# A change to a kernel

A Trainium2 kernel in raw Bass. Each change is traced through the code before it is run; then its result is given, and at the end why.

## The inputs

The reference program's inputs, by name, type and shape:

~~~text
x: float32 [32, 64, 128]
ctx_1024: float32 [32, 64, 128]
mask_BxS2_bf1: bool [32, 64]
L0_xattn_sa_wq: float32 [128, 1024]
L0_xattn_sa_bq: float32 [1024]
L0_xattn_sa_wk: float32 [128, 1024]
L0_xattn_sa_bk: float32 [1024]
L0_xattn_sa_wv: float32 [128, 1024]
L0_xattn_sa_bv: float32 [1024]
L0_xattn_sa_wo: float32 [1024, 128]
L0_xattn_sa_bo: float32 [128]
L0_xattn_ca_wq: float32 [128, 1024]
L0_xattn_ca_bq: float32 [1024]
L0_xattn_ca_wk: float32 [128, 1024]
L0_xattn_ca_bk: float32 [1024]
L0_xattn_ca_wv: float32 [128, 1024]
L0_xattn_ca_bv: float32 [1024]
L0_xattn_ca_wo: float32 [1024, 128]
L0_xattn_ca_bo: float32 [128]
L0_xattn_ffn_w1: float32 [128, 512]
L0_xattn_ffn_b1: float32 [512]
L0_xattn_ffn_w2: float32 [512, 128]
L0_xattn_ffn_b2: float32 [128]
L0_xattn_ln1_g: float32 [128]
L0_xattn_ln1_b: float32 [128]
L0_xattn_ln2_g: float32 [128]
L0_xattn_ln2_b: float32 [128]
L0_xattn_ln3_g: float32 [128]
L0_xattn_ln3_b: float32 [128]
L1_xattn_Wq: float32 [128, 1024]
L1_xattn_Wk: float32 [128, 1024]
L1_xattn_Wv: float32 [128, 1024]
L1_xattn_Wo: float32 [1024, 128]
L1_xattn_ln_gamma: float32 [128]
L1_xattn_ln_beta: float32 [128]
~~~

## The kernel

This version passes the check below. Parts that the changes do not touch are left out, as marked.

~~~python
from contextlib import ExitStack
import numpy as np
import concourse.bass as bass
from concourse import mybir
ALU = mybir.AluOpType
ACT = mybir.ActivationFunctionType
F32 = mybir.dt.float32
F32R = mybir.dt.float32r
BF16 = mybir.dt.bfloat16
AX_X = mybir.AxisListType.X
B, S, E = 32, 64, 128
H, D = 16, 64
PAIRS = H // 2
UNITS = B // 2
CU = 2
CT = CU * 128
LAYERS = 3
N = LAYERS * UNITS
# ... lines 19 to 23 left out
FIRST, END = -2, N + 2
def projected(u):
    g = u // 2 + 1
    return g if g < N // 2 else None
def ffn_chunk(u):
    g = (u - 5) // 2
    return g if u % 2 and UNITS // 2 <= g < UNITS else None
def attends(u):
    return 0 <= u < N
def turns(u):
    return 0 <= u - 1 < N
def finishes(u):
    return 0 <= u - 2 < N
def rotary(u):
    return projected(u) is not None and projected(u) * 2 // UNITS == 2
def split_heads(u):
    return 2 * UNITS <= u < N
def heads_in_ring(u):
    return finishes(u) and u >= 2 * UNITS
def turned_in(u):
    return projected(u + 1) if u % 2 else projected(u)
def turn_in_step(g):
    return 2 * g - 3 if by_head(2 * g - 2) else 2 * g - 2
def by_head(u):
    return attends(u) and rotary(u)
# ... lines 49 to 57 stand in the diff
    deferred = [("PP", j, "A") for j in range(2)] if defers(u - 1) else []
    result = [("Y", 0, "D")] if finishes(u) else []
    project = []
    if projected(u) is not None:
# ... lines 62 to 81 stand in the diff
    def before(self, u):
        return sum(len(self.events[v]) for v in range(FIRST, u))
    def at(self, u, *event):
        return self.before(u) + self.events[u].index(event) + 1
FILL = Tally(lambda u: [(n, j) for n, j, _ in fills(u)])
EMPTY_A = Tally(lambda u: [(n, j) for n, j, who in fills(u) if "A" in who])
EMPTY_D = Tally(lambda u: [(n, j) for n, j, who in fills(u) if "D" in who])
ALL_FILLS = [(u, n, j, who) for u in range(FIRST, END) for n, j, who in fills(u)]
# ... lines 90 to 112 stand in the diff
PSTEP = Tally(lambda u: residual_steps(u)
# ... lines 114 to 143 stand in the diff
    with ctx:
        def sb(name, shape, dt=F32):
            return ctx.enter_context(nc.sbuf_tensor(name, shape, dt))
        def psum(name):
            return ctx.enter_context(nc.psum_tensor(name, [128, 512], F32))
        def sem(name):
            return ctx.enter_context(nc.semaphore(name))
        X = sb("X", [128, UNITS, E])
# ... lines 152 to 167 left out
        bo, gain, shift_, b2 = across[:, 0:2, :], across[:, 2:6, :], across[:, 6:10, :], across[:, 10, :]
        bvwo = sb("bvwo", [128, 2, E])
        eye = sb("eye", [128, 128])
        eye_bf = sb("eye_bf", [128, 128], BF16)
# ... lines 172 to 174 left out
        fold = sb("fold", [128, 2 * 32], BF16)
        valid = sb("valid", [128, LAYERS, UNITS])
        rope = sb("rope", [128, 2, 4, S])
        qT = sb("qT", [128, 2, PAIRS, CT])
        kT = sb("kT", [128, 2, PAIRS, CT])
        vv = sb("vv", [128, 2, 2, PAIRS, D])
        probs = sb("probs", [128, 2, H, S])
        probsT = sb("probsT", [128, 2, 512])
# ... lines 183 to 190 stand in the diff
        zn = sb("zn", [128, E])
        stat = sb("stat", [128, 6])
        mv = sb("mv", [128, 2, 2])
        small = sb("small", [128, 3])
        minus_half = sb("minus_half", [128, 1])
# ... lines 196 to 203 left out
        fz = sb("fz", [128, 2, E])
        fstat = sb("fstat", [128, 2, 6])
        fmv = sb("fmv", [128, 2, 2])
        frstd = sb("frstd", [128, 2])
        ps_a = ctx.enter_context(nc.psum_tensor("ps_a", [128, 4, 512], F32))
# ... lines 209 to 218 left out
        first_loaded = sem("first_loaded")
# ... lines 220 to 223 left out
        setup_dve = sem("setup_dve")
        bvwo_done = sem("bvwo_done")
        bvwo_read = sem("bvwo_read")
        filled = sem("filled")
        act_emptied = sem("act_emptied")
        dve_emptied = sem("dve_emptied")
# ... lines 230 to 233 left out
        normed_rest = sem("normed_rest")
        weighted = sem("weighted")
        headed = sem("headed")
        dve_step = sem("dve_step")
        pool_step = sem("pool_step")
        repeated = sem("repeated")
        rotated = sem("rotated")
# ... lines 241 to 249 left out
        READY = 4
        FIRST_MASKED, FIRST_VALID, MASKED, FOLD = 2, 5, 7, 23
        VALID = {4: (0, slice(4, 10), 10), 5: (0, slice(10, 16), 13), 6: (1, slice(0, 8), 16), 7: (1, slice(8, 16), 19)}
        def parts_ready(layer, n):
            return layer + (2 if n == 0 else 1)
# ... lines 255 to 263 stand in the diff
            return x, (cT_hi[:, place, :, :], cT_lo[:, place, :, :]) if layer else x
        def by_unit(columns):
            return columns.rearrange("e (u t) -> e u t", u=CU)
        def turned(j):
            a, b = (turn[:, j % 2, k, :].rearrange("d (h t) -> d h t", h=2) for k in range(2))
            return a, b[:, ::-1, :]
# ... lines 270 to 276 left out
        def _(sp):
# ... lines 278 to 280 left out
            sp.dma_start(X[:, 0:CU, :], tokens[:, 0:CU, :]).then_inc(first_x_loaded, 16)
# ... lines 282 to 298 left out
            result = out.rearrange("(u b) s e -> (b s) u e", b=2)
            for u in range(1, END + 1):
# ... lines 301 to 309 left out
                if 2 * UNITS <= done < N:
                    if by_vector(u - 1):
                        sp.wait_ge(dve_step, VSTEP.at(u - 1, "out"))
                    else:
                        sp.wait_ge(pool_step, PSTEP.at(u - 1, "out", 0))
                    v = done % 2
                    sp.dma_start(result[:, done % UNITS:done % UNITS + 1, :], y_out[:, v:v + 1, :]).then_inc(stored[v], 16)
# ... lines 317 to 319 left out
        def _(pe):
# ... lines 321 to 324 left out
                return mm(dst, w[1], x[0], start=False, stop=True)
            def scores(u):
                par, v, layer = u // 2 % 2, u % 2, u // UNITS
                if by_head(u - 1):
# ... lines 329 to 336 stand in the diff
                if layer == 2:
                    if u == 2 * UNITS:
                        pe.wait_ge(setup_dve, FOLD)
                        pe.wait_ge(headed, HEADED.before(u))
                    for i in range(4):
                        for b in range(2):
                            of = slice(32 * i, 32 * i + 32)
# ... lines 344 to 346 left out
                    for quad in range(H // 4):
                        for half in range(2):
                            for i in range(4):
                                for b in range(2):
                                    t = (2 * v + b) * S
                                    of = slice(32 * i, 32 * i + 32)
# ... lines 353 to 357 left out
                for h in range(2):
                    for b in range(2):
                        of = slice(64 * h, 64 * h + 64)
# ... lines 361 to 363 left out
                for p in range(PAIRS):
                    for h in range(2):
                        for b in range(2):
                            t = (2 * v + b) * S
                            of = slice(64 * h, 64 * h + 64)
# ... lines 369 to 372 left out
            def weight_values(u):
# ... lines 374 to 382 left out
                for p in range(PAIRS):
                    for g in range(2):
                        for b in range(2):
                            c = g ^ b
                            of = slice(64 * g, 64 * g + 64)
                            q = 128 * (p % HALF) + 64 * b
                            before, last = last, mm(head_bank(u, b)[64 * c:64 * c + 64, 64 * p:64 * p + 64],
# ... lines 390 to 396 left out
            def out_of_bank(u, name, j):
                who = {(n, k): w for n, k, w in fills(u)}[name, j]
                if "A" in who:
                    pe.wait_ge(act_emptied, EMPTY_A.at(u, name, j))
                if "D" in who:
                    pe.wait_ge(dve_emptied, EMPTY_D.at(u, name, j))
            def bank_free(u, at):
                n = FILL.before(u) + at
                if n >= BANKS:
                    was_u, was_name, was_j, who = ALL_FILLS[n - BANKS]
                    if "A" in who:
                        pe.wait_ge(act_emptied, EMPTY_A.at(was_u, was_name, was_j))
                    if "D" in who:
                        pe.wait_ge(dve_emptied, EMPTY_D.at(was_u, was_name, was_j))
            def fill(u, at, name, j):
                bank = ring(u, at)
                bank_free(u, at)
                if name == "T":
                    g = turned_in(u)
                    layer, first = g * CU // UNITS, g * CU % UNITS
                    if layer == 0:
                        pe.wait_ge([first_x_loaded, second_x_loaded][g] if g < 2 else x_loaded, 16)
                    elif layer == 1:
# ... lines 420 to 426 stand in the diff
                        last = nc.tensor.transpose(bank[:, CT + 128 * k:CT + 128 * k + 128], C[:, first + k, :], eye[:, :])
                elif name == "V":
                    if j == 0 and u % UNITS == 0:
                        pe.wait_ge(w_ready[2], parts_ready(u // UNITS, 2))
# ... lines 431 to 433 left out
                    x = [s[:, u % 2, S * j:S * j + 2 * S] for s in inputs_of(g)[1]]
                    w = [s[:, :].rearrange("e (p h d) -> e p h d", h=2, d=D)[:, :, j, :] for s in (w_hi[2], w_lo[2])]
                    mm(bank[:, :], x[0], w[0], start=True, stop=False)
                    mm(bank[:, :], x[0], w[1], start=False, stop=False)
# ... lines 438 to 444 stand in the diff
                    for pp in range(HALF):
                        at_head = 2 * (HALF * j + pp)
                        last = nc.tensor.transpose(bank[:, 128 * pp:128 * pp + 128],
                                                   probs[:, unit % 2, at_head:at_head + 2, :].rearrange("q h k -> q (h k)"),
                                                   eye[:, :])
                elif name[0] in "QK":
# ... lines 451 to 453 left out
                    if j == 0:
                        pe.wait_ge(act_emptied, EMPTY_A.at(turn_in_step(g), "T", 0))
                        pe.wait_ge(dve_emptied, EMPTY_D.at(turn_in_step(g), "T", 0))
                        if g * CU % UNITS == 0:
                            pe.wait_ge(w_ready[n_w], parts_ready(g * CU // UNITS, n_w) - (1 if name == "Q" and g == 0 else 0))
                    if (name, j, g) == ("Q", 2, 0):
                        pe.wait_ge(w_ready[0], 2)
                    for k in range(2):
                        of = slice(256 * j + k, 256 * j + 256, 2) if name[1:] == "r" else slice(128 * (2 * j + k), 128 * (2 * j + k) + 128)
                        last = split_product(by_unit(bank[:, CT * k:CT * k + CT]),
# ... lines 464 to 470 stand in the diff
                    if u - 2 in (0, 2 * UNITS):
                        pe.wait_ge(wo_loaded, 32 if layer < 2 else 48)
                    for p in range(PAIRS):
                        last = mm(bank[:, 0:E], headsT[:, p, :, :].rearrange("r b q -> r (b q)"), wo[:, layer % 2, p, :],
                                  start=(p == 0), stop=(p == PAIRS - 1))
                elif name == "FT":
                    pe.wait_ge(pool_step, PSTEP.at(u - 2, "out", 0))
# ... lines 478 to 480 left out
                elif name == "F1":
                    if j == 0:
                        pe.wait_ge(setup_pool, W1_SPLIT)
                        pe.wait_ge(act_emptied, EMPTY_A.at(u, "FT", 0))
                        pe.wait_ge(dve_emptied, EMPTY_D.at(u, "FT", 0))
# ... lines 486 to 529 left out
        def _(act):
            def empty(u, at, name, j):
                bank = ring(u, at)
                act.wait_ge(filled, FILL.before(u) + at + 1)
                if name == "O":
                    ins = nc.scalar.activation(headsT[:, :, j, :], bank[:, :].rearrange("r (p q) -> r p q", q=S), ACT.Copy)
                elif name == "T":
                    g = turned_in(u)
                    for k, (hi, _) in enumerate(inputs_of(g)[:2 if g * CU // UNITS == 1 else 1]):
                        ins = nc.scalar.activation(hi[:, :, 0:2 * S], by_unit(bank[:, CT * k:CT * k + CT]), ACT.Copy)
                elif name == "FT":
                    ins = nc.scalar.activation(x2T_hi[:, :], bank[:, 0:CT], ACT.Copy)
                elif name == "V":
                    ins = nc.scalar.activation(vv[:, u % 2, j, :, :].rearrange("k p d -> k (p d)"), bank[:, :], ACT.Copy)
                elif name in ("P", "PP"):
                    ins = nc.scalar.activation(probsT[:, j, :], bank[:, :], ACT.Copy)
                elif name in ("Q", "K"):
                    g = projected(u)
                    to, bias = (qT, bq) if name == "Q" else (kT, bk)
                    for k in range(2):
                        p = 2 * j + k
                        ins = nc.scalar.activation(to[:, g % 2, p, :], bank[:, CT * k:CT * k + CT], ACT.Identity,
                                                   bias=bias[:, g * CU // UNITS, p:p + 1])
                elif name == "F1":
                    for k in range(2):
                        c = 2 * j + k
                        ins = nc.scalar.activation(hT[:, c, :], bank[:, CT * k:CT * k + CT], ACT.Relu,
# ... lines 557 to 563 left out
            def exponentials(u, j):
                if j == 0 and defers(u - 1):
                    act.wait_ge(filled, FILL.at(u, "PP", 1))
                if by_head(u):
                    act.wait_ge(dve_step, VSTEP.at(u, "max", 0) if split_heads(u) else VSTEP.at(u, "eighth"))
                    for n in range(8 * j, 8 * j + 8):
                        if split_heads(u):
                            scale, bank, k = 1.0, n % 4, n // 4
                            at = 4 * bank + k
                        else:
                            scale, bank, k = float(D) ** -0.5, n % 2, n // 2
                            at = PAIRS * bank + k
                        ins = nc.scalar.activation(probs[:, u % 2, n, :], ps_a[:, bank, 64 * k:64 * k + 64], ACT.Exp,
                                                   bias=top[:, at:at + 1], scale=scale)
                    ins.then_inc(exped, 1)
# ... lines 579 to 582 left out
                    nc.scalar.activation(p, p, ACT.Exp).then_inc(exped, 1)
                    return
                p = probs[:, u % 2, j::2, :]
                nc.scalar.activation(p, p, ACT.Exp, scale=float(D) ** -0.5).then_inc(exped, 1)
            def normalise_rest(u):
# ... lines 588 to 594 stand in the diff
                    return
                layer, n = new_weights(u, after_input)
                if (layer, n) == (0, 0):
                    act.wait_ge(half_loaded, 16)
                    nc.scalar.activation(w_hi[0][:, 0:H * D // 2], w_raw[0][:, 0:H * D // 2], ACT.Copy).then_inc(w_hi_ready[0], 1)
                    act.wait_ge(w_loaded[0], 16)
                    nc.scalar.activation(w_hi[0][:, H * D // 2:H * D], w_raw[0][:, H * D // 2:H * D], ACT.Copy)\
                      .then_inc(w_hi_ready[0], 1)
# ... lines 603 to 609 stand in the diff
                if u != FIRST:
# ... lines 611 to 618 stand in the diff
                    waiting = list(range(2))
                    for at, (name, j, who) in enumerate(fills(u)):
                        if "A" not in who:
                            continue
# ... lines 623 to 640 stand in the diff
                if finishes(u) and not heads_in_ring(u):
                    heads_out(u)
                if u == 1:
                    for layer in range(2):
                        act.wait_ge(bvwo_done, layer + 1)
# ... lines 646 to 651 stand in the diff
            def empty(u, at):
                name, j, _ = fills(u)[at]
# ... lines 654 to 662 stand in the diff
                    dve.wait_ge(filled, FILL.before(u) + at + 1)
                if name == "T":
                    g = turned_in(u)
                    for k, (hi, lo) in enumerate(inputs_of(g)[:2 if g * CU // UNITS == 1 else 1]):
                        ins = V.tensor_tensor(lo[:, :, 0:2 * S], by_unit(bank[:, CT * k:CT * k + CT]),
                                              hi[:, :, 0:2 * S].bitcast(F32), ALU.subtract)
                elif name == "FT":
                    ins = V.tensor_tensor(x2T_lo[:, :], bank[:, 0:CT], x2T_hi[:, :].bitcast(F32), ALU.subtract)
                elif name in ("Q", "K"):
                    g = projected(u)
                    to, bias = (qT, bq) if name == "Q" else (kT, bk)
                    for k in range(2):
                        p = 2 * j + k
                        ins = V.tensor_scalar(to[:, g % 2, p, :], bank[:, CT * k:CT * k + CT],
                                              bias[:, g * CU // UNITS, p:p + 1], None, ALU.add)
                elif name[1:] == "r":
                    ins = V.tensor_tensor(turn[:, j % 2, :, :].rearrange("d a (h b t) -> d a h b t", h=2, t=S),
                                          bank[:, None, :].broadcast_to([128, 2, 512])
                                          .rearrange("d a (h b t) -> d a h b t", h=2, t=S),
                                          rope[:, "QK".index(name[0]), :, None, :].broadcast_to([128, 4, 4, S])
# ... lines 683 to 689 stand in the diff
                elif name == "Y":
                    add, unit = res[:, None, :], (u - 2) % UNITS
                    if residual_steps(u):
                        dve.wait_ge(pool_step, PSTEP.at(u, "res"))
                    else:
                        dve.wait_ge(pool_step, PSTEP.at(u - 2, "out", 0))
# ... lines 696 to 712 stand in the diff
                    dve.wait_ge(dve_step, VSTEP.at(u, "stat"))
                    V.bn_aggr(mv[:, u % 2, :], stat[:, :]).then_inc(dve_step, 1)
                    if by_vector(u):
                        v = u % 2
                        dve.wait_ge(dve_step, VSTEP.at(u, "mv"))
                        dve.wait_ge(stored[v], (u - 2 - 2 * UNITS) // 2 * 16)
                        V.scalar_tensor_tensor(z[:, v, :], z[:, v, :], mv[:, v, 0:1], gain[:, 3, :],
                                               ALU.subtract, ALU.mult).then_inc(dve_step, 1)
                        dve.wait_ge(dve_step, VSTEP.at(u, "gain"))
# ... lines 722 to 732 stand in the diff
                    return ps_a[:, 2 * j:2 * j + 2, 0:256].rearrange("q m (f k) -> q m f k", k=S)
                return ps_a[:, j, :].rearrange("q (p k) -> q p k", k=S)
            def maximum(u, j):
                dve.wait_ge(scored, SCORED.at(u))
                if split_heads(u):
                    V.tensor_reduce(top[:, :].rearrange("q (m f) -> q m f", m=4),
                                    ps_a[:, :, 0:256].rearrange("q m (f k) -> q m f k", k=S), AX_X, ALU.max,
                                    negate=by_head(u)).then_inc(dve_step, 1)
                else:
                    V.tensor_reduce(top[:, PAIRS * j:PAIRS * j + PAIRS], score_heads(u, j), AX_X, ALU.max)\
                     .then_inc(dve_step, 1)
                    if by_head(u) and j == 1:
                        dve.wait_ge(dve_step, VSTEP.at(u, "max", 1))
                        V.tensor_scalar(top[:, :], top[:, :], -float(D) ** -0.5, None, ALU.mult).then_inc(dve_step, 1)
            def shift(u, j):
                if j == 0 and defers(u - 1):
                    dve.wait_ge(filled, FILL.at(u, "PP", 1))
                dve.wait_ge(dve_step, VSTEP.at(u, "max", 0 if split_heads(u) else j))
                if split_heads(u):
                    V.tensor_tensor(probs[:, u % 2, :, :].rearrange("q (f m) k -> q m f k", m=4)[:, 2 * j:2 * j + 2, :, :],
                                    score_heads(u, j),
                                    top[:, :].rearrange("q (m f) -> q m f", m=4)[:, 2 * j:2 * j + 2, :, None]
                                    .broadcast_to([128, 2, 4, S]), ALU.subtract).then_inc(shifted, 1)
                else:
                    V.tensor_tensor(probs[:, u % 2, j::2, :], score_heads(u, j),
                                    top[:, PAIRS * j:PAIRS * j + PAIRS, None].broadcast_to([128, PAIRS, S]), ALU.subtract)\
                     .then_inc(shifted, 1)
            def sums(u):
                beside_exponentials(u)
# ... lines 762 to 782 stand in the diff
                    return
                layer, n = new_weights(u, after_input)
                if (layer, n) == (0, 0):
                    for k in range(2):
                        half = slice(H * D // 2 * k, H * D // 2 * (k + 1))
# ... lines 788 to 794 left out
            def masks(units):
                V.tensor_scalar(mask[:, 1, units, :, :], mask_u8[:, units, :, :], -NEG, NEG, ALU.mult, ALU.add)\
                 .then_inc(setup_dve, 1)
            def causal_masks(units, ready):
                dve.wait_ge(setup_dve, ready)
                n = units.stop - units.start
                V.tensor_tensor(mask[:, 0, units, :, :].rearrange("q u b k -> q (u b) k"),
                                mask[:, 1, units, :, :].rearrange("q u b k -> q (u b) k"),
                                causal[:, None, :].broadcast_to([128, 2 * n, S]), ALU.min).then_inc(setup_dve, 1)
            def keys_at_all(kind, units, masked, count):
                dve.wait_ge(setup_dve, masked)
                for b in range(2):
                    of = slice(64 * b, 64 * b + 64)
                    V.tensor_reduce(valid[of, kind, units], mask[of, kind, units, b, :], AX_X, ALU.max).then_inc(setup_dve, 1)
                dve.wait_ge(setup_dve, count - 1)
                V.tensor_scalar(valid[:, kind, units], valid[:, kind, units], NEG / 2, None, ALU.is_gt).then_inc(setup_dve, 1)
                dve.wait_ge(setup_dve, count)
            def beside_exponentials(u):
                if u == 2:
                    masks(slice(READY, UNITS))
                elif u == 3:
                    causal_masks(slice(READY, UNITS), MASKED - 1)
# ... lines 817 to 822 stand in the diff
                masks(slice(0, READY))
                causal_masks(slice(0, READY), FIRST_MASKED - 1)
            V.memset(valid[:, 2, :], 1.0)
            for u in range(FIRST, END):
                if u == -1:
# ... lines 828 to 839 stand in the diff
                        shift(u, j)
# ... lines 841 to 847 stand in the diff
                        split_rest(u, j == 1)
                        if u == -2 and j == 1:
                            dve.wait_ge(first_loaded, 16)
                    else:
                        empty(u, j)
        @block.gpsimd
        def _(pool):
            G = nc.gpsimd
            def chain(u, *event):
                pool.wait_ge(pool_step, PSTEP.at(u, *event))
            def settled(u, *event):
                if PSTEP.at(u, *event) > 1:
                    pool.wait_ge(pool_step, PSTEP.at(u, *event) - 1)
            def repeat(u):
                pool.wait_ge(act_emptied, EMPTY_A.at(u, "T", 0))
                pool.wait_ge(dve_emptied, EMPTY_D.at(u, "T", 0))
                for part in inputs_of(projected(u))[1]:
                    last = G.tensor_copy(part[:, :, 2 * S:3 * S], part[:, :, 0:S].bitcast(F32))
                last.then_inc(repeated, 1)
            def rotate(u, groups):
# ... lines 868 to 874 stand in the diff
                    pool.wait_ge(dve_emptied, EMPTY_D.at(u - 1, "Y", 0))
                settled(u, "rbias")
                G.tensor_tensor(zn[:, :], bvwo[:, layer, :], valid[:, layer, unit:unit + 1].broadcast_to([128, E]), ALU.mult)\
                 .then_inc(pool_step, 1)
                chain(u, "rbias")
                G.tensor_tensor(zn[:, :], zn[:, :], bo[:, layer, :], ALU.add).then_inc(pool_step, 1)
                chain(u, "rbo")
                G.tensor_tensor(res[:, :], zn[:, :], X[:, unit, :], ALU.add).then_inc(pool_step, 1)
            def layer_norm(u, src, stats, dst, n, eps):
                tt = G.tensor_tensor
                settled(u, "eps", 0)
                tt(small[:, 0:1], stats[:, 1:2], epsilon[:, eps:eps + 1], ALU.add).then_inc(pool_step, 1)
                chain(u, "eps", 0)
                tt(small[:, 1:2], small[:, 0:1], minus_half[:, :], ALU.pow).then_inc(pool_step, 1)
# ... lines 889 to 891 left out
                tt(small[:, 2:3], stats[:, 0:1], small[:, 1:2], ALU.mult).then_inc(pool_step, 1)
                tt(zn[:, :], src, small[:, 1:2].broadcast_to([128, E]), ALU.mult).then_inc(pool_step, 1)
                chain(u, "scaled", 0)
                tt(zn[:, :], zn[:, :], small[:, 2:3].broadcast_to([128, E]), ALU.subtract).then_inc(pool_step, 1)
# ... lines 896 to 990 left out
~~~

## The check

Each version is built for the chip and then run in the instruction-level simulator with its race detector on. The run must end, and the outputs must be finite and agree with the reference within bounds. A version can fail by a data race, a semaphore race, a deadlock, NaN or inf, wrong values, a read of memory that it has not written, or a refusal by the build. The simulator fills memory that was never written with NaN and refuses most reads of bytes that still belong to an earlier tile. The race detector takes semaphore waits and drains, with what follows from them, as order. Queue order serves between TensorE's matmuls and transposes, except in the row-tile case below; on another engine it does not order a compute instruction's write after an earlier compute instruction's read, whatever the distance. It also counts as data races, when nothing orders them, two engines on one PSUM bank and 32-partition quadrant, reads included; two matmuls from different row tiles of one tiling mode into one bank and quadrant; and two Pool instructions in which different Q7 cores both read or both write the same 16 partitions, the cores being counted from each operand's start partition. A wait on an engine's compute instruction covers its earlier compute instructions. Most reads of SBUF or PSUM bytes last written under another tensor's name are refused, padding included.

## Change 1, to the kernel above

~~~diff
--- before.py
+++ after.py
@@ -49,9 +49,15 @@
 def defers(u):
     return by_head(u) and u > 2 * UNITS - 1
 def turned_by(u):
-    return "AA" if by_head(u) else "AD" if u >= N - 2 else "DD"
+    return "AA" if by_head(u) or u == N - 2 else "DA" if u > N - 2 else "DD"
+def rest_by_scalar(u):
+    return by_head(u) and by_head(u + 1)
+def gain_step(f):
+    return f + 1 if f >= 2 * UNITS - 3 else f
+def gained(u):
+    return next((f for f in (u - 1, u) if ffn_chunk(f) is not None and gain_step(f) == u), None)
 def fills(u):
-    heads = [("O", b, "A") for b in range(2)] if heads_in_ring(u) else []
+    heads = [("O", b, "D" if u == END - 1 and b else "A") for b in range(2)] if heads_in_ring(u) else []
     turn_in = [("T", 0, "AD")] if u % 2 == 0 and projected(u) is not None and not by_head(u) else []
     values = [("V", j, "A") for j in range(2)] if attends(u) else []
     probabilities = [("P", j, turned_by(u)[j]) for j in range(2)] if turns(u) and not defers(u) else []
@@ -62,20 +68,17 @@
         name = "K" if u % 2 else "Q"
         for j in range(4):
             project.append((name + "r", j, "D") if rotary(u) else (name, j, "AAAD"[j]))
-    late = u > 0 and u % UNITS == 0
-    early, late = ([], values) if late else (values, [])
     next_in = [("T", 0, "AD")] if u % 2 and by_head(u + 1) else []
     if by_head(u):
         ffn = [("FT", 0, "AD")], [("F1", 0, "A"), ("F1", 1, "A")], [("F2", 0, "D")]
         into, inside, outof = ffn if ffn_chunk(u) is not None else ([], [], [])
-        return deferred + into + project[:2] + heads + project[2:] + values + inside + result + probabilities + outof + next_in
+        return deferred + into + project[:2] + heads + project[2:] + values + inside + result + outof + probabilities + next_in
     if ffn_chunk(u) is not None:
-        return [("FT", 0, "AD")] + early + probabilities + project[:2] + [("F1", 0, "A"), ("F1", 1, "A")] + project[2:] \
-            + [("F2", 0, "D")] + result + late + next_in
+        return [("FT", 0, "AD")] + values + probabilities + [("F1", 0, "A"), ("F1", 1, "A")] + project + [("F2", 0, "D")] \
+            + result + next_in
     if u % 2:
-        return heads + early + probabilities + project + result
-    k = len(project) // 2
-    return deferred + heads + turn_in + early + probabilities + project[:k] + result + project[k:] + late
+        return heads + values + probabilities + project + result
+    return deferred + heads + turn_in + values + probabilities + project[:3] + result + project[3:]
 class Tally:
     def __init__(self, events):
         self.events = {u: [tuple(e) for e in events(u)] for u in range(FIRST, END)}
@@ -90,23 +93,26 @@
 SCORED = Tally(lambda u: [()] if attends(u) else [])
 SHIFTED = Tally(lambda u: [(0,), (1,)] if attends(u) and not by_head(u) else [])
 EXPED = Tally(lambda u: [(0,), (1,)] if attends(u) else [])
-NORMED = Tally(lambda u: ([(0,)] if by_head(u) else [(0,), (1,)]) if attends(u) else [])
-NORMED_REST = Tally(lambda u: [()] if by_head(u) else [])
+NORMED = Tally(lambda u: ([(0,)] if rest_by_scalar(u) else [(0,), (1,)]) if attends(u) else [])
+NORMED_REST = Tally(lambda u: [()] if rest_by_scalar(u) else [])
 WEIGHTED = Tally(lambda u: [()] if finishes(u) and not heads_in_ring(u) else [])
 HEADED = Tally(lambda u: [(0,), (1,)] if finishes(u) and not heads_in_ring(u) else [])
 def by_vector(u):
     return u == END - 1
 def vector_steps(u):
-    softmax = [("sum",), ("recip",)] + ([] if split_heads(u) else [("rinv",)]) if attends(u) else []
-    ffn = [("fstat", 0), ("fstat", 1), ("fmv", 0), ("fmv", 1), ("fgain", 0), ("fgain", 1)] if ffn_chunk(u) is not None else []
-    ffn_out = [("fout", 0), ("fout", 1)] if ffn_chunk(u - 1) is not None else []
-    result = [("stat",), ("mv",)] if finishes(u) else []
-    quick = [("gain",), ("out",)] if by_vector(u) else []
-    maxima = ([("max", 0)] if split_heads(u) else [("max", 0), ("max", 1)]) if attends(u) else []
-    if by_head(u):
-        return maxima + ([] if split_heads(u) else [("eighth",)]) + result + ffn + ffn_out + softmax
-    return maxima + softmax + ffn + result + ffn_out + quick
-VSTEP = Tally(vector_steps)
+    steps = []
+    for name, at, *_ in vector_order(u):
+        if name == "max":
+            steps += [("max", at)] + ([("eighth",)] if by_head(u) and not split_heads(u) and at else [])
+        elif name == "sum":
+            steps += [("sum",), ("recip",)] + ([] if split_heads(u) else [("rinv",)])
+        elif name == "fstat":
+            steps += [("fstat", 0), ("fstat", 1), ("fmv", 0), ("fmv", 1)]
+        elif name in ("fgain", "fout"):
+            steps += [(name, 0), (name, 1)]
+        elif name == "empty" and fills(u)[at][0] == "Y":
+            steps += [("stat",), ("mv",)] + ([("gain",), ("out",)] if by_vector(u) else [])
+    return steps
 LN_STEPS = ["eps", "rstd", "mr", "scaled", "norm", "gain"]
 def residual_steps(u):
     return [("rbias",), ("rbo",), ("res",)] if finishes(u) and u - 2 < 2 * UNITS else []
@@ -114,30 +120,39 @@
               + ([("fres",)] if ffn_chunk(u) is not None else [])
               + ([(n, 0) for n in (LN_STEPS[:2] if by_vector(u) else LN_STEPS + ["out"])] if finishes(u) else [])
               + ([("feps",), ("frstd",)] if ffn_chunk(u) is not None else []))
-ROTATED = Tally(lambda u: [(n, j) for n, j, _ in fills(u) if n[1:] == "r"])
+def rotations(name, j):
+    return (0, 1) if (name, j) == ("Kr", 3) else (1,)
+ROTATED = Tally(lambda u: [(n, j, v) for n, j, _ in fills(u) if n[1:] == "r" for v in rotations(n, j)])
 def vector_order(u):
     emptied = [("empty", at) for at, (_, _, who) in enumerate(fills(u)) if "D" in who]
     if not attends(u):
         return (emptied[:1] + [("weights", 0), ("weights", 1)] + emptied[1:]) if u < 0 else emptied
-    before = [("norm", u - 1, 0)] if by_head(u - 1) else []
-    ffn_out = [("fout", 0)] if ffn_chunk(u - 1) is not None else []
+    before = [("norm", j, u - 1) for j in range(1 if rest_by_scalar(u - 1) else 2)] if by_head(u - 1) else []
+    maxima = [("max", 0)] + ([] if split_heads(u) else [("max", 1)])
+    fgain = [("fgain", 0)] if gained(u) is not None else []
+    fout = [("fout", 0)] if ffn_chunk(u - 2) is not None else []
+    names = [fills(u)[at][0] for _, at in emptied]
+    def those(*wanted):
+        return [e for e, n in zip(emptied, names) if n in wanted]
+    weights, more_weights = [("weights", 0)], [("weights", 1)]
+    ffn = those("F2")
+    stat = [("fstat", 0)] if ffn else []
     if by_head(u):
-        n = 4 if ffn_chunk(u) is None else 5
-        turn_in = [e for e in emptied if fills(u)[e[1]][0] == "T"]
-        early, late = ([("weights", 0)], []) if u == 2 * UNITS else ([], [("weights", 0)])
-        return [("max", 0)] + ([] if split_heads(u) else [("max", 1)]) + emptied[:n - 2] + early + emptied[n - 2:n] + before \
-            + [e for e in emptied[n:] if e not in turn_in] + ffn_out + [("sum", 0)] + late + turn_in
-    names = [fills(u)[at][0] for _, at in emptied]
-    turn_in = [e for e, n in zip(emptied, names) if n == "FT" or n == "T" and u % 2 == 0]
-    turned = [e for e, n in zip(emptied, names) if n == "P"]
-    rest = [e for e in emptied if e not in turn_in + turned]
-    early, late = ([("weights", 0)], []) if u == UNITS else ([], [("weights", 0)])
-    return [("max", 0)] + ([] if split_heads(u) else [("max", 1)]) + before + turn_in + [("shift", 0), ("shift", 1)] + turned \
-        + early + [("sum", 0), ("norm", u, 0)] + rest[:1] + [("norm", u, 1)] + late + rest[1:] + ffn_out
+        return maxima + those("FT") + those("Qr", "Kr") + before + fgain + [("sum", 0)] + more_weights + fout + those("Y") + ffn \
+            + those("T") + stat
+    head = maxima + before + those("FT") + ([] if u % 2 else those("T")) + [("shift", 0), ("shift", 1)] + those("P")
+    if by_head(u + 1):
+        return head + [("sum", 0), ("norm", 0, u)] + weights + those("K") + [("norm", 1, u)] + fout + more_weights + ffn \
+            + those("Y", "T") + stat
+    if u % 2:
+        return head + more_weights + [("sum", 0), ("norm", 0, u)] + those("K") + [("norm", 1, u)] + weights + fout + ffn \
+            + stat + fgain + those("Y")
+    return head + [("sum", 0), ("norm", 0, u), ("norm", 1, u)] + weights + those("Y", "Q")
+VSTEP = Tally(vector_steps)
 def scalar_order(u):
     emptied = [(at, n, j) for at, (n, j, who) in enumerate(fills(u)) if "A" in who]
-    late_values = u > 0 and u % UNITS == 0
-    ahead = [e for e in emptied if e[1] in ("PP", "O", "FT") or e[1] == "T" and u % 2 == 0 or e[1] == "V" and not late_values]
+    ahead = [e for e in emptied if e[1] in ("PP", "O", "FT") or e[1] == "T" and u % 2 == 0
+             or e[1] == "V" and (e[2] == 0 or u != N - 1)]
     return ahead, [e for e in emptied if e not in ahead]
 def build(nc, a, out):
     ctx = ExitStack()
@@ -183,8 +198,8 @@
         headsT = sb("headsT", [128, PAIRS, 2, S])
         top = sb("top", [128, H])
         total = sb("total", [128, H])
-        inv = sb("inv", [128, H])
-        rinv = sb("rinv", [128, H])
+        inv = sb("inv", [128, 2, H])
+        rinv = sb("rinv", [128, 2, H])
         turn = sb("turn", [128, 2, 2, 512])
         res = sb("res", [128, E])
         z = sb("z", [128, 2, E])
@@ -255,9 +270,9 @@
         def new_weights(u, after_input=False):
             if u < 0:
                 return {(-2, False): (0, 0), (-2, True): (0, 1), (-1, False): (0, 2)}.get((u, after_input))
-            if not after_input and UNITS - 3 <= u <= 2 * UNITS and u % UNITS in (13, 14, 0):
-                return (u + 3) // UNITS, {13: 0, 14: 1, 0: 2}[u % UNITS]
-            return None
+            return {(UNITS - 3, False): (1, 0), (UNITS - 2, False): (1, 1), (UNITS - 1, True): (1, 2),
+                    (2 * UNITS - 3, False): (2, 0), (2 * UNITS - 3, True): (2, 1), (2 * UNITS - 1, True): (2, 2)}\
+                .get((u, after_input))
         def inputs_of(g):
             layer, place = g * CU // UNITS, g % (UNITS // CU)
             x = (xT_hi[:, g % 2, :, :], xT_lo[:, g % 2, :, :])
@@ -329,8 +344,8 @@
                     pe.wait_ge(exped, EXPED.before(u))
                 elif SHIFTED.before(u):
                     pe.wait_ge(shifted, SHIFTED.before(u))
-                if layer == 2 and v == 0:
-                    pe.wait_ge(rotated, ROTATED.before(u))
+                if layer == 2:
+                    pe.wait_ge(rotated, ROTATED.at(u - 1 - v, "Kr", 3, v))
                 elif v == 0:
                     pe.wait_ge(act_emptied, EMPTY_A.at(u - 1, "K", 2))
                     pe.wait_ge(dve_emptied, EMPTY_D.at(u - 1, "K", 3))
@@ -420,7 +435,7 @@
                         pe.wait_ge(late_loaded, 32)
                         pe.wait_ge(pool_step, PSTEP.at(g * CU + 1 - UNITS + 2, "out", 0))
                     else:
-                        pe.wait_ge(dve_step, VSTEP.at(g * CU + 6 - UNITS, "fout", 1))
+                        pe.wait_ge(dve_step, VSTEP.at(g * CU + 7 - UNITS, "fout", 1))
                     for k in range(CU):
                         last = nc.tensor.transpose(bank[:, 128 * k:128 * k + 128], X[:, first + k, :], eye[:, :])
                     for k in range(CU if layer == 1 else 0):
@@ -438,7 +453,7 @@
                     last = mm(bank[:, :], x[1], w[0], start=False, stop=True)
                 elif name in ("P", "PP"):
                     unit = u - len(name)
-                    if by_head(unit) and j == 1:
+                    if rest_by_scalar(unit) and j == 1:
                         pe.wait_ge(normed_rest, NORMED_REST.at(unit))
                     else:
                         pe.wait_ge(normed, NORMED.at(unit, j))
@@ -464,7 +479,8 @@
                                              [s[:, of] for s in (w_hi[n_w], w_lo[n_w])], x)
                 elif name == "Y":
                     if heads_in_ring(u):
-                        pe.wait_ge(act_emptied, EMPTY_A.at(u, "O", 1))
+                        for b in range(2):
+                            out_of_bank(u, "O", b)
                     else:
                         pe.wait_ge(headed, HEADED.at(u, 1))
                     layer = (u - 2) // UNITS
@@ -588,7 +604,8 @@
                 act.wait_ge(dve_step, VSTEP.at(u, "recip" if split_heads(u) else "rinv"))
                 factor = inv if split_heads(u) else rinv
                 for n in range(8, 16):
-                    ins = nc.scalar.activation(probs[:, u % 2, n, :], probs[:, u % 2, n, :], ACT.Copy, scale=factor[:, n:n + 1])
+                    ins = nc.scalar.activation(probs[:, u % 2, n, :], probs[:, u % 2, n, :], ACT.Copy,
+                                               scale=factor[:, u % 2, n:n + 1])
                 ins.then_inc(normed_rest, 1)
             def split_high(u, after_input=False):
                 if new_weights(u, after_input) is None:
@@ -603,7 +620,10 @@
                     return
                 act.wait_ge(w_loaded[n], 16 * (layer + 1))
                 if layer:
-                    act.wait_ge(filled, FILL.before(u))
+                    if not after_input:
+                        act.wait_ge(filled, FILL.before(u))
+                    else:
+                        act.wait_ge(filled, FILL.at(u, "K", 3) if n == 1 else FILL.at(u, "V", 1))
                 ins = nc.scalar.activation(w_hi[n][:, :], w_raw[n][:, :], ACT.Copy)
                 ins.then_inc(w_hi_ready[n], 1)
             for u in range(FIRST, END):
@@ -611,8 +631,6 @@
                     split_high(u)
                 if u == 2:
                     act.wait_ge(const_loaded, 16 * N_CONST)
-                if by_head(u - 1) and not by_head(u):
-                    normalise_rest(u - 1)
                 if by_head(u):
                     if finishes(u) and not heads_in_ring(u):
                         heads_out(u)
@@ -623,18 +641,20 @@
                         while waiting and ((name, j) == ("V", 0) or (name, j) == ("O", 0) and len(waiting) == 2):
                             exponentials(u, waiting.pop(0))
                         empty(u, at, name, j)
-                        if by_head(u - 1) and (name, j) == ("V", 1):
-                            normalise_rest(u - 1)
+                        if (name, j) == (("F1", 1) if ffn_chunk(u) is not None else ("V", 1)):
+                            split_high(u, after_input=True)
+                            if by_head(u - 1):
+                                normalise_rest(u - 1)
                     continue
                 ahead, behind = scalar_order(u)
                 for at, name, j in ahead:
                     empty(u, at, name, j)
-                    if name == "T":
-                        if u == FIRST:
-                            split_high(u)
+                    if (name, u) == ("T", FIRST):
+                        split_high(u)
                         split_high(u, after_input=True)
-                        if u == -2:
-                            act.wait_ge(first_loaded, 16)
+                        act.wait_ge(first_loaded, 16)
+                    if (name, j, u) == ("V", 1, UNITS - 1):
+                        split_high(u, after_input=True)
                 if attends(u):
                     for j in range(2):
                         exponentials(u, j)
@@ -646,6 +666,8 @@
                         nc.scalar.activation(bvwo[:, layer, :], ps_a[:, 2 + layer, 0:E], ACT.Copy).then_inc(bvwo_read, 1)
                 for at, name, j in behind:
                     empty(u, at, name, j)
+                    if (name, j, u) == ("K", 2, 2 * UNITS - 3):
+                        split_high(u, after_input=True)
         @block.vector
         def _(dve):
             V = nc.vector
@@ -654,9 +676,9 @@
                 bank = ring(u, at)
                 if name[1:] == "r":
                     if j >= 2:
-                        dve.wait_ge(rotated, ROTATED.at(u, name, j - 2))
+                        dve.wait_ge(rotated, ROTATED.at(u, name, j - 2, 1))
                     elif ROTATED.before(u):
-                        dve.wait_ge(rotated, ROTATED.before(u))
+                        dve.wait_ge(rotated, ROTATED.at(u - 1, "Qr" if u % 2 else "Kr", j + 2, 1))
                 if name in ("T", "FT"):
                     dve.wait_ge(act_emptied, EMPTY_A.at(u, name, j))
                 else:
@@ -683,7 +705,11 @@
                                           .rearrange("d (a h) b t -> d a h b t", a=2), ALU.mult)
                 elif name == "P":
                     ins = V.tensor_copy(probsT[:, j, :], bank[:, :])
+                elif name == "O":
+                    ins = V.tensor_copy(headsT[:, :, j, :], bank[:, :].rearrange("r (p q) -> r p q", q=S))
                 elif name == "F2":
+                    if ffn_chunk(u - 2) is not None:
+                        dve.wait_ge(dve_step, VSTEP.at(u, "fout", 1))
                     dve.wait_ge(pool_step, PSTEP.at(u, "fres"))
                     ins = V.tensor_tensor(fz[:, :, :], bank[:, 0:2 * E].rearrange("t (v e) -> t v e", v=2),
                                           fres[:, :, :], ALU.add)
@@ -696,17 +722,6 @@
                         add = X[:, unit:unit + 1, :]
                     ins = V.tensor_tensor(z[:, u % 2:u % 2 + 1, :], bank[:, None, 0:E], add, ALU.add)
                 ins.then_inc(dve_emptied, 1)
-                if name == "F2":
-                    dve.wait_ge(dve_emptied, EMPTY_D.at(u, "F2", 0))
-                    for v in range(2):
-                        V.bn_stats(fstat[:, v, :], fz[:, v, :]).then_inc(dve_step, 1)
-                    for v in range(2):
-                        dve.wait_ge(dve_step, VSTEP.at(u, "fstat", v))
-                        V.bn_aggr(fmv[:, v, :], fstat[:, v, :]).then_inc(dve_step, 1)
-                    for v in range(2):
-                        dve.wait_ge(dve_step, VSTEP.at(u, "fmv", v))
-                        V.scalar_tensor_tensor(fz[:, v, :], fz[:, v, :], fmv[:, v, 0:1], gain[:, 2, :],
-                                               ALU.subtract, ALU.mult).then_inc(dve_step, 1)
                 if name == "Y":
                     dve.wait_ge(dve_emptied, EMPTY_D.at(u, "Y", 0))
                     V.bn_stats(stat[:, :], z[:, u % 2, :]).then_inc(dve_step, 1)
@@ -722,11 +737,24 @@
                         dve.wait_ge(pool_step, PSTEP.at(u, "rstd", 0))
                         V.scalar_tensor_tensor(y_out[:, v, :], z[:, v, :], small[:, 1:2], shift_[:, 3, :],
                                                ALU.mult, ALU.add).then_inc(dve_step, 1)
+            def ffn_stats(u):
+                dve.wait_ge(dve_emptied, EMPTY_D.at(u, "F2", 0))
+                for v in range(2):
+                    V.bn_stats(fstat[:, v, :], fz[:, v, :]).then_inc(dve_step, 1)
+                for v in range(2):
+                    dve.wait_ge(dve_step, VSTEP.at(u, "fstat", v))
+                    V.bn_aggr(fmv[:, v, :], fstat[:, v, :]).then_inc(dve_step, 1)
+            def ffn_gain(u):
+                for v in range(2):
+                    dve.wait_ge(dve_step, VSTEP.at(gained(u), "fmv", v))
+                    V.scalar_tensor_tensor(fz[:, v, :], fz[:, v, :], fmv[:, v, 0:1], gain[:, 2, :],
+                                           ALU.subtract, ALU.mult).then_inc(dve_step, 1)
             def ffn_out(u):
-                dve.wait_ge(pool_step, PSTEP.at(u - 1, "frstd"))
+                f = u - 2
+                dve.wait_ge(pool_step, PSTEP.at(f, "frstd"))
                 for v in range(2):
-                    dve.wait_ge(dve_step, VSTEP.at(u - 1, "fgain", v))
-                    V.scalar_tensor_tensor(X[:, (u - 6 + v) % UNITS, :], fz[:, v, :], frstd[:, v:v + 1], shift_[:, 2, :],
+                    dve.wait_ge(dve_step, VSTEP.at(gain_step(f), "fgain", v))
+                    V.scalar_tensor_tensor(X[:, (f - 5 + v) % UNITS, :], fz[:, v, :], frstd[:, v:v + 1], shift_[:, 2, :],
                                            ALU.mult, ALU.add).then_inc(dve_step, 1)
             def score_heads(u, j):
                 if split_heads(u):
@@ -762,21 +790,19 @@
                 dve.wait_ge(exped, EXPED.at(u, 1))
                 V.tensor_reduce(total[:, :], probs[:, u % 2, :, :], AX_X, ALU.add).then_inc(dve_step, 1)
                 dve.wait_ge(dve_step, VSTEP.at(u, "sum"))
-                if by_head(u - 1):
-                    dve.wait_ge(normed_rest, NORMED_REST.at(u - 1))
-                V.reciprocal(inv[:, :], total[:, :]).then_inc(dve_step, 1)
+                V.reciprocal(inv[:, u % 2, :], total[:, :]).then_inc(dve_step, 1)
                 if split_heads(u):
                     return
                 dve.wait_ge(dve_step, VSTEP.at(u, "recip"))
                 unit = u % UNITS
-                V.tensor_scalar(rinv[:, :], inv[:, :], valid[:, u // UNITS, unit:unit + 1], None, ALU.mult)\
+                V.tensor_scalar(rinv[:, u % 2, :], inv[:, u % 2, :], valid[:, u // UNITS, unit:unit + 1], None, ALU.mult)\
                  .then_inc(dve_step, 1)
             def normalise(u, j):
                 if j == 0:
                     dve.wait_ge(dve_step, VSTEP.at(u, "recip" if split_heads(u) else "rinv"))
                 p = probs[:, u % 2, 8 * j:8 * j + 8, :]
                 factor = inv if split_heads(u) else rinv
-                V.tensor_tensor(p, p, factor[:, 8 * j:8 * j + 8, None].broadcast_to([128, 8, S]), ALU.mult)\
+                V.tensor_tensor(p, p, factor[:, u % 2, 8 * j:8 * j + 8, None].broadcast_to([128, 8, S]), ALU.mult)\
                  .then_inc(normed, 1)
             def split_rest(u, after_input):
                 if new_weights(u, after_input) is None:
@@ -817,6 +843,11 @@
                 elif u in VALID:
                     kind, units, count = VALID[u]
                     keys_at_all(kind, units, MASKED, count)
+                elif u == 8:
+                    for i in range(4):
+                        of = slice(32 * i, 32 * i + 32)
+                        V.tensor_copy(fold[of, :].rearrange("r (two c) -> r two c", two=2),
+                                      eye_bf[of, None, of].broadcast_to([32, 2, 32])).then_inc(setup_dve, 1)
             def before_m1():
                 dve.wait_ge(mask_loaded, 16)
                 dve.wait_ge(setup_pool, CAUSAL)
@@ -828,12 +859,7 @@
                     before_m1()
                 if u == 0:
                     keys_at_all(0, slice(0, READY), FIRST_MASKED, FIRST_VALID)
-                if u == 8:
-                    for i in range(4):
-                        of = slice(32 * i, 32 * i + 32)
-                        V.tensor_copy(fold[of, :].rearrange("r (two c) -> r two c", two=2),
-                                      eye_bf[of, None, of].broadcast_to([32, 2, 32])).then_inc(setup_dve, 1)
-                for name, *which, j in vector_order(u):
+                for name, j, *unit in vector_order(u):
                     if name == "max":
                         maximum(u, j)
                     elif name == "shift":
@@ -841,7 +867,11 @@
                     elif name == "sum":
                         sums(u)
                     elif name == "norm":
-                        normalise(which[0], j)
+                        normalise(unit[0], j)
+                    elif name == "fstat":
+                        ffn_stats(u)
+                    elif name == "fgain":
+                        ffn_gain(u)
                     elif name == "fout":
                         ffn_out(u)
                     elif name == "weights":
@@ -868,7 +898,11 @@
                 for j in groups:
                     name, to = ("Kr", kT) if u % 2 else ("Qr", qT)
                     pool.wait_ge(dve_emptied, EMPTY_D.at(u, name, j))
-                    G.tensor_tensor(to[:, projected(u) % 2, 2 * j:2 * j + 2, :], *turned(j), ALU.add).then_inc(rotated, 1)
+                    parts = rotations(name, j)
+                    for v in parts:
+                        of = slice(128 * v, 128 * v + 128) if len(parts) == 2 else slice(0, CT)
+                        G.tensor_tensor(to[:, projected(u) % 2, 2 * j:2 * j + 2, of], *[t[:, :, of] for t in turned(j)],
+                                        ALU.add).then_inc(rotated, 1)
             def residual(u):
                 layer, unit = (u - 2) // UNITS, (u - 2) % UNITS
                 if u > 2:
~~~

### Trace

1. Hunks in diff order.
 - Helpers and `fills`: who empties P and O late in the run; order of V, F1, P, F2, Y.
 - `NORMED`, `NORMED_REST`, `vector_steps`, `VSTEP`: counts of semaphores normed, normed_rest, dve_step.
 - `rotations`, `ROTATED`, `vector_order`, `scalar_order`: the last Kr rotation becomes two increments; queue orders change.
 - `inv`, `rinv`: two slots by `u % 2`.
 - `new_weights`, `split_high`: w_hi and w_lo rewritten at other units.
 - PE waits: rotated, fout, normed_rest, O.
 - Act: normalise_rest and after-input splits move.
 - DVE: O copy, F2 wait, `ffn_stats`, `ffn_gain`, `ffn_out` at f+2, fold copy inside `sums(8)`.
 - Pool: `rotate` split into column halves.

2. Ranges. UNITS=16, N=48, END=50. `projected(u)=u//2+1`, so by_head holds for 30..45, split_heads for 32..47, rest_by_scalar for 30..44, ffn chunks at odd 21..35. gain_step is f up to 27 and f+1 from 29; fout is at f+2 (23..37).

3. Does the DVE queue still match `EMPTY_D`, which counts in fills order?
 - u=20: fills D = T,P0,P1,Y,Q3; queue T, shifts, P, then `those("Y","Q")`. Equal.
 - u=21: FT,P0,P1,K3,F2,Y both ways.
 - u=29: FT,P0,P1,K3,F2,Y,T both ways.
 - u=31: FT,Kr0..3,Y,F2,T both ways.
 - u=46: Y. u=47 and 48: P0,Y. u=49: O1,Y.
 
 For Act at 47 the order is O0,O1,V0,V1,P1, with V1 and P1 behind, equal to fills. At 29 it is FT,V0,V1,F1,K0..2,T. The tallies hold.

4. `VSTEP` now derives from `vector_order`. "sum" gives sum, recip and rinv if not split; "fstat" gives four; "fgain" and "fout" two; Y stat, mv. The emitting functions increment in that sequence. `eighth` is added only for at=1 at 30 and 31, as `maximum` emits it.

5. `inv[:, u%2]`: the wait on normed_rest before the reciprocal is gone. Can the reciprocal of u overwrite a factor Act still reads?
 The same slot was read by `normalise_rest(u-2)`, run by Act in unit u-1. `sums(u)` first does `dve.wait_ge(exped, EXPED.at(u, 1))`, and exp(u) is later on Act, so the wait covers it. DVE's own `normalise(u-2)` ran in unit u-2 or u-1, before sum(u); `dve.wait_ge(dve_step, VSTEP.at(u, "sum"))` covers it. `total` is covered too: exp(u) follows a max(u) whose increment is after recip(u-1).

6. Unit 45: Act no longer normalises its upper heads. `before` at 46 has j=0 and 1, NORMED counts two for 45, and PE takes `NORMED.at(45, j)` since rest_by_scalar(45) is false. Units 30..44 get one normed and one normed_rest; Act issues the latter in unit u+1 after V1, or after F1 1 when a chunk is there. PP(u) reads them in unit u+2; P(31) reads 30's after F2 in the same unit, and Act's F1 1 precedes it. No cycle.

7. P(46) is now emptied wholly by Act ("AA"). DVE's shift(47) writes probs[1], which P(46) transposes. Does DVE still see those reads end?
 defers(46) is false, so shift has no PP wait. But Y(46) follows P0,P1 in fills, and DVE empties Y(46), after `dve.wait_ge(filled, FILL.before(u) + at + 1)`, before unit 47. That wait covers the earlier transposes on the TensorE queue.

8. Rotations. Kr 3 counts (Kr,3,0) for columns 0..127 and (Kr,3,1) for 128..255. scores(32), v=0, reads t=0..127 and waits at(31,"Kr",3,0); scores(33) reads 128..255 and waits at(31,"Kr",3,1). Qr and Kr 0..2 come earlier on Pool. The turn buffer: j=0,1 wait for group j+2 of the previous unit with v=1, the last part in both cases. Overwriting kT parity 0 at u=34 comes after DVE's max(34), which waited on scores(34), later on PE than scores(33). Both Pool operands cover all partitions, so each core keeps its own sixteen, and the halves are disjoint.

9. FFN chain, f=21: F2, stats, gain in unit 21, fout in 23 ahead of F2(23). F2 adds `dve.wait_ge(dve_step, VSTEP.at(u, "fout", 1))`, so fz is not overwritten early. f=29: stats in 29, gain in 30 (`gained(30)=29`), fout in 31 before F2(31). f=35: gain 36, fout 37; by_head units carry both entries.
 fmv(f+2) comes after fout(f), which waited frstd(f), so Pool has finished with fmv(f). X slots: f-5+v equals the old u-6+v at u=f+1. T for g=16 waits at 23, g=23 at 37, and 2g-9 matches both; T itself is in 29 and 43.

10. Weights. w2 for layer 1 at (15,True): Act waits filled V1 of 15, the last layer-0 V; V(16) waits w_ready. w1 for layer 2 at (29,True): waits K3 of 29, the last layer-1 K; first use Kr at 31. w2 for layer 2 at 31 after F1 1, waiting V1 of 31; DVE does the rest after sum(31). w0 for layer 2 at 29: Q ended in 28. Each entry is reached by exactly one call on Act and one weights entry on DVE: 15 and 31 through `more_weights`, 29 through both. The raw weights' loads are in omitted lines, so what SP waits on for these earlier uses is not visible.

11. Could the ring order lock? The ring length is omitted; four is assumed here. At 29: FT,V0,V1,P0,P1,F1 0,F1 1,K0..K3,F2,Y,T. K3 reuses F1 1's bank (Act, before K0); F2 reuses K0's. DVE's `more_weights` waits on Act's split after K2, which waits only K3's fill. At 31, F1 1 reuses Kr3's bank, emptied early; Y reuses V0's, after exp on Act; T reuses Y's. Sum(31) waits exp(31), which needs only max(31). No loop is found.

12. O1 at 49 goes to DVE: `V.tensor_copy(headsT[:, :, j, :], ...)` reads one PSUM bank and writes SBUF, legal. Its filled wait follows Y(48)'s reads of headsT on PE. Y(49) uses `out_of_bank(u, "O", b)`, which waits on DVE for b=1 and Act for b=0.

13. The fold copy in `sums(8)`: VALID ends at 19 in unit 7 and four copies give 23 = FOLD, used at 32. The source is read no earlier than before. V at 16, formerly late, now stands like V at the other even layer-1 units up to 28.

14. No fault is found in the printed lines. The riskiest access is shift(47) over probs[1], closed by DVE's filled wait for Y(46); next is the reciprocal without normed_rest, closed by the exped wait. What remains is the omitted SP and PE order. The forecast is that the version passes.

Verdict before the run: it passes the check (chance of passing: 82 in 100).

### Result

The version passed the check. It also gave the right result on a Trainium2 chip.

## Why change 1 passed

A near version failed with a data race:

~~~text
RaceCondition: Single-core race (core 0)
WRITE(fz) without proper synchronization with prior op READ(fz) which is DVE instruction #436, but this WRITE is only synchronized with DVE instructions through #431.
Prior Instruction I-9852 : DVE TensorScalarPtr wait:S[dve_step]>=153 out=[dt.float32@X_set:[[2048, 128], [1, 128]]] in=[dt.float32@fz_set:[[256, 128], [1, 128]], dt.float32@frstd_set:[[2, 128], [1, 1]], dt.float32@across_set+1024:[[1408, 128], [1, 128]]] op0=AluOpType.mult reverse0=False op1=AluOpType.add reverse1=False apply_transpose=False is_tensor_scalar_addr=False is_scalar_tensor_tensor=True is_tensor_tensor_scan=False negate_second_output=False  update:S[dve_step]++1
[cut]
~~~

From that version to this one:

~~~diff
--- before.py
+++ after.py
@@ -709,4 +709,6 @@
                     ins = V.tensor_copy(headsT[:, :, j, :], bank[:, :].rearrange("r (p q) -> r p q", q=S))
                 elif name == "F2":
+                    if ffn_chunk(u - 2) is not None:
+                        dve.wait_ge(dve_step, VSTEP.at(u, "fout", 1))
                     dve.wait_ge(pool_step, PSTEP.at(u, "fres"))
                     ins = V.tensor_tensor(fz[:, :, :], bank[:, 0:2 * E].rearrange("t (v e) -> t v e", v=2),
~~~

The place most likely to break is `fz`. The change moves the last read of it, `ffn_out`, from the unit after the chunk to two units after, directly ahead of the next chunk's F2 when unit u has weights and `fout` in its order `weights + fout + ffn`. In unit 23, `fout` reads `fz[:, v, :]` for f=21, and F2(23) then overwrites all of `fz`, both on DVE.

The check's rule decides: queue order on an engine other than TensorE does not order a write after an earlier read. The line that holds is `dve.wait_ge(dve_step, VSTEP.at(u, "fout", 1))`, a count of 170 in unit 23; covering the second `fout`, it covers both.

The near version lacks just that wait. Its message names a WRITE of `fz` after the READ by #436, ordered only through #431. The reader waits for `dve_step` 153, which recounts as `("fgain", 0)` of unit 21, so it is `fout` v=0 for f=21; the unnamed writer is likely F2(23). F2's waits on `filled` and on "fres" do not follow that read.

In the earlier kernel `fout` stood in unit f+1, and dve_step waits of the next unit, as in `shift`, came before its F2. The near version on a chip: not run.

The trace in hindsight. The forecast was right. Step 9 decided it: it names the added F2 wait as what keeps fz from being overwritten early, though step 14 ranks other accesses as riskiest.

False: step 8, "Overwriting kT parity 0 at u=34"; unit 34 writes qT, and kT parity 0 is rewritten at 35, still after max(34). Step 11, "waits only K3's fill"; Act also waits on `w_loaded[n]` for 48. Step 11, "needs only max(31)"; exp(31) waits for `"eighth"`, after both maxima.

Step 11 assumed the ring length, and steps 10 and 14 left SP's omitted lines open. The passing run shows no deadlock or race there in the simulator.

To carry over. When a change moves the last read of a single-buffered tile next to the same engine's next write of it, look for a semaphore wait covering that read before the write; on an engine other than TensorE the check does not take queue order for it.
